# A change to a kernel

A Trainium2 kernel in raw Bass. Each change is traced through the code before it is run; then its result is given, and at the end why.

## The inputs

The reference program's inputs, by name, type and shape:

~~~text
L0_attn_x: float32 [8, 512, 128]
L0_attn_Wq: float32 [1024, 128]
L0_attn_Wk: float32 [1024, 128]
L0_attn_Wv: float32 [1024, 128]
L0_attn_Wo: float32 [128, 1024]
L0_attn_bo: float32 [128]
L0_attn_q_scale: float32 [16, 1, 64]
L0_attn_k_scale: float32 [16, 1, 64]
L0_ffn_proj_w: float32 [8, 128]
L0_ffn_proj_b: float32 [8]
L0_ffn_expert_bias: float32 [8]
L0_ffn_fc1_w: float32 [8, 256, 128]
L0_ffn_fc1_b: float32 [8, 256]
L0_ffn_fc2_w: float32 [8, 128, 256]
L0_ffn_fc2_b: float32 [8, 128]
L0_ffn_sh1_w: float32 [512, 128]
L0_ffn_sh1_b: float32 [512]
L0_ffn_sh2_w: float32 [128, 512]
L0_ffn_sh2_b: float32 [128]
L0_c: float32 [8, 128]
L0_wmod: float32 [128, 768]
~~~

## The kernel

This version passes the check below. Parts that the changes do not touch are left out, as marked.

~~~python
from contextlib import ExitStack
import concourse.bass as bass
from concourse import mybir
P = 128
ALU = mybir.AluOpType
ACT = mybir.ActivationFunctionType
AX = mybir.AxisListType
F32 = mybir.dt.float32
F32R = mybir.dt.float32r
I32 = mybir.dt.int32
U32 = mybir.dt.uint32
LN_EPS = 1e-5
# ... lines 13 to 21 left out
def after(engine, semaphore, value):
    if not (isinstance(value, int) and value <= 0):
        engine.wait_ge(semaphore, value)
def rsqrt_guess(nc, out, half, x, done):
    nc.vector.tensor_scalar(half, x, -0.5, None, ALU.mult)
    nc.vector.tensor_scalar(out.bitcast(I32), x.bitcast(I32), -0.5, RSQRT_MAGIC, ALU.mult, ALU.add).then_inc(done, 1)
def rsqrt_newton(nc, pool, out, half, tmp, c15, step, done):
    for k in range(3):
        if k:
            pool.wait_ge(step, done + 4 * k)
        nc.gpsimd.tensor_tensor(tmp, out, out, ALU.mult).then_inc(step, 1)
        pool.wait_ge(step, done + 4 * k + 1)
        nc.gpsimd.tensor_tensor(tmp, tmp, half, ALU.mult).then_inc(step, 1)
        pool.wait_ge(step, done + 4 * k + 2)
        nc.gpsimd.tensor_tensor(tmp, tmp, c15, ALU.add).then_inc(step, 1)
        pool.wait_ge(step, done + 4 * k + 3)
        nc.gpsimd.tensor_tensor(out, out, tmp, ALU.mult).then_inc(step, 1)
NEWTON_OPS = 12
def adaln_attention_moe(nc, x, Wq, Wk, Wv, Wo, bo, q_scale, k_scale, proj_w, proj_b, expert_bias,
                        fc1_w, fc1_b, fc2_w, fc2_b, sh1_w, sh1_b, sh2_w, sh2_b, c, wmod, out):
    B, N, C = x.shape
    H, DH = q_scale.shape[0], q_scale.shape[2]
    E, EH = fc1_b.shape
    SH = sh1_b.shape[0]
    NT = N // P
    HP = H // 2
    TT = B * NT
# ... lines 49 to 51 left out
    assert C == P and DH == 64 and N == 512 and HP % 4 == 0 and EH == 2 * P and SH % P == 0
    x_tok = x.rearrange("b (t p) c -> p (b t) c", p=P)
    out_tok = out.rearrange("b (t p) c -> b p t c", p=P)
    with ExitStack() as whole:
        whole.enter_context(nc.allow_non_contiguous_dma(reason="a few small vectors go on partitions"))
        def alloc(scope):
            def sb(name, shape, dt=F32):
                return scope.enter_context(nc.sbuf_tensor(name, shape, dt))
            def pb(name, shape=(P, 512)):
                return scope.enter_context(nc.psum_tensor(name, list(shape), F32))
            def sem(name):
                return scope.enter_context(nc.semaphore(name))
            return sb, pb, sem
        sb, pb, sem = alloc(whole)
        x1_all = sb("x1_all", [P, TT, C])
# ... lines 67 to 73 left out
        bank = [pb(f"bank{i}") for i in range(8)]
        with ExitStack() as scope:
            sb, pb, sem = alloc(scope)
            wqkv_h = sb("wqkv_h", [P, 3, H * DH], F32R)
            wqkv_l = sb("wqkv_l", [P, 3, H * DH], F32R)
# ... lines 79 to 84 stand in the diff
                raw_o = sb("raw_o", [P, H * DH])
                wmod_sb = sb("wmod_sb", [P, 6 * C])
# ... lines 87 to 97 left out
                s_small = sem("s_small")
# ... lines 99 to 101 left out
                s_wl = sem("s_wl")
                s_exp = sem("s_exp")
# ... lines 104 to 124 stand in the diff
                        for n in range(4):
                            pe.wait_ge(s_w[n], 16)
                            for half in range(2):
                                for r in range(4):
                                    chunk = 4 * half + r
                                    src = raw[:, n, chunk] if n < 3 else raw_o[:, chunk * P:(chunk + 1) * P]
                                    last = nc.tensor.transpose(bank[2 * n + half][:, r * P:(r + 1) * P], src, ident[:])
                                last.then_inc(s_wt, 1)
                        pe.wait_ge(s_silu, 3)
                        pe.wait_ge(s_wl, 1)
                        for v in range(6):
                            last = nc.tensor.matmul(bank[0][:, v * B:(v + 1) * B], wmod_sb[:, v * C:(v + 1) * C],
                                                    siluT[:], start=True, stop=True)
                        last.then_inc(s_mod, 1)
# ... lines 139 to 143 left out
                    def _(act):
                        act.dma_start(cT[:], c.rearrange("b c -> c b")).then_inc(s_mod_in, 16)
                        act.dma_start(wmod_sb[:], wmod).then_inc(s_mod_in, 16)
                        act.dma_start(bo_col[:], bo.rearrange("(c o) -> c o", o=1)).then_inc(s_small, 16)
                        act.dma_start(sh2b_col[:], sh2_b.rearrange("(c o) -> c o", o=1)).then_inc(s_small, 16)
                        for h in range(2):
                            act.dma_start(qs_col[h * DH:(h + 1) * DH, :],
                                          q_scale.rearrange("(hp two) o d -> two d (hp o)", two=2)[h]).then_inc(s_small, 16)
                            act.dma_start(ks_col[h * DH:(h + 1) * DH, :],
                                          k_scale.rearrange("(hp two) o d -> two d (hp o)", two=2)[h]).then_inc(s_small, 16)
                        act.dma_start(projT[:], proj_w.rearrange("e c -> c e")).then_inc(s_small, 16)
                        act.dma_start(projb_row[:], proj_b.partition_broadcast(P)).then_inc(s_small, 16)
                        act.wait_ge(s_mod_in, 32)
                        nc.scalar.activation(eT[:], cT[:], ACT.Exp, scale=-1.0).then_inc(s_exp, 1)
                        for j in range(8):
                            act.wait_ge(s_wt, j + 1)
                            nc.scalar.activation(weight_part((wqkv_h, wo_h), j // 2, j % 2), bank[j][:],
                                                 ACT.Copy).then_inc(s_wh, 1)
                    @block.vector
                    def _(dve):
                        dve.wait_ge(s_exp, 1)
                        nc.vector.tensor_scalar(eT[:], eT[:], 1.0, None, ALU.add).then_inc(s_silu, 1)
                        dve.wait_ge(s_silu, 1)
# ... lines 167 to 177 stand in the diff
                        dve.wait_ge(s_mod, 1)
                        nc.vector.tensor_copy(mod_sb[:], bank[0][:, 0:6 * B]).then_inc(s_mc, 1)
# ... lines 180 to 182 left out
                        for v in (CA, CB):
                            nc.vector.tensor_scalar(modT[:, v], mod_sb[:, v * B:(v + 1) * B], 1.0, None, ALU.add)
                        for k, v in enumerate((GA, GB)):
                            nc.vector.tensor_scalar(signT[:, k], mod_sb[:, v * B:(v + 1) * B], 0.0, 2.0,
                                                    ALU.is_ge, ALU.mult).then_inc(s_mc, 1)
                            nc.vector.scalar_tensor_tensor(out=clampT[:, k], in0=mod_sb[:, v * B:(v + 1) * B],
                                                           scalar=-1.0, in1=mod_sb[:, v * B:(v + 1) * B],
                                                           op0=ALU.mult, op1=ALU.max).then_inc(s_mc, 1)
# ... lines 191 to 193 left out
                        for k, v in enumerate((GA, GB)):
                            nc.vector.scalar_tensor_tensor(out=modT[:, v], in0=signT[:, k], scalar=-1.0,
                                                           in1=clampT[:, k], op0=ALU.add, op1=ALU.mult).then_inc(s_mc, 1)
                        dve.wait_ge(s_mc, 8)
                        nc.vector.tensor_scalar(modT[:, GA_BO], modT[:, GA], bo_col[:], None, ALU.mult)
                        nc.vector.tensor_scalar(modT[:, GB_B2], modT[:, GB], sh2b_col[:], None, ALU.mult)
# ... lines 200 to 202 left out
            qk_tok = sb("qk_tok", [P, 2, NT, 2 * P])
            v_tok = sb("v_tok", [P, 4, NT, P])
            sq = sb("sq", [P, NT, 2 * P])
            ss = sb("ss", [P, NT * 4])
# ... lines 207 to 215 stand in the diff
            probsT = sb("probsT", [P, 2, 2, NT, N])
            neg_max = sb("neg_max", [P, S_TILES])
# ... lines 218 to 220 left out
            inv_row = sb("inv_row", [P, N])
            oT = sb("oT", [P, N])
# ... lines 223 to 237 stand in the diff
            pj_copied = sem("pj_copied")
            v_copied = sem("v_copied")
            sq_done = sem("sq_done")
# ... lines 241 to 248 stand in the diff
            qh_done = sem("qh_done")
            ql_done = sem("ql_done")
# ... lines 251 to 265 left out
            av_done = sem("av_done")
            o_done = sem("o_done")
# ... lines 268 to 278 stand in the diff
            y_done = sem("y_done")
            yT_ready = sem("yT_ready")
# ... lines 281 to 289 left out
            LAST = B - 1
            P_LAG = 3
            def over_batches(engine, batch):
                batch(0)
                with engine.Fori(1, LAST) as b:
                    batch(b)
                batch(LAST)
            def is_const(b, value):
                return isinstance(b, int) and b == value
            with nc.Block() as block:
                @block.sync
                def _(sp):
                    def stacks(u, hp):
                        sp.wait_ge(kl_done, u + 1)
                        for head in range(2):
# ... lines 305 to 308 left out
                            sp.dma_start(dst[own:own + DH].bitcast(F32), src[:, QH:QL:-1].bitcast(F32)).then_inc(there, 16)
                            sp.dma_start(dst[other:other + DH].bitcast(F32), src[:, QL:QH].bitcast(F32)).then_inc(there, 16)
                    def batch(b):
                        for hp in range(HP):
                            stacks(HP * b + hp, hp)
# ... lines 314 to 327 stand in the diff
                        nc.tensor.matmul(o, hT_h[:, toks], wqkv_l[:, :, cols], start=False, stop=False)
                        nc.tensor.matmul(o, hT_l[:, toks], wqkv_h[:, :, cols], start=False,
                                         stop=True).then_inc(pj_ready, 1)
                    def transpose_q(u, hp, *free):
# ... lines 332 to 334 left out
                        for t in range(NT):
                            last = nc.tensor.transpose(XT_BANK[:, t * P:(t + 1) * P], qk_tok[:, hp % 2, t, 0:P], ident[:])
                        last.then_inc(qt_ready, 1)
                    def transpose_k(u, hp):
                        pe.wait_ge(ql_done, u + 1)
                        for t in range(NT):
                            last = nc.tensor.transpose(XT_BANK[:, t * P:(t + 1) * P], qk_tok[:, hp % 2, t, P:2 * P], ident[:])
                        last.then_inc(kt_ready, 1)
# ... lines 343 to 354 left out
                    def transpose_probs(u, i):
                        pe.wait_ge(p_done, S_TILES * u + i + 1)
                        semaphore, count = {0: (t_dve, -1), 1: (t_dve, 0), 2: (t_dve, 1), 7: (t_dve, 2)}.get(i, (t_act, i - 2))
                        after(pe, semaphore, 4 * u + count)
                        for j in range(NT):
                            last = nc.tensor.transpose(T_BANK[i % 2][:, j * P:(j + 1) * P],
                                                       probs[:, i % 4, j * P:(j + 1) * P], ident[:])
                        last.then_inc(t_ready, 1)
                    def inverse_rows(u, hp, pj):
                        pe.wait_ge(wide_done, u + 1)
                        pe.wait_ge(v_copied, pj)
                        after(pe, r_copied, u)
                        for t in range(NT):
                            last = nc.tensor.transpose(PJ_BANK[:, t * P:(t + 1) * P],
                                                       inv_wide[:, t].rearrange("p h d -> p (h d)"), ident[:])
                        last.then_inc(r_ready, 1)
                    def weigh_values(u, hp, j):
# ... lines 372 to 375 left out
                        for head in range(2):
                            rows = slice(head * DH, (head + 1) * DH)
                            last = nc.tensor.matmul(O_BANK[rows, :], v_tok[:, hp % 4, j, rows],
                                                    probsT[:, hp % 2, head, j], start=(j == 0), stop=(j == NT - 1),
                                                    skip_group_check=True)
                        if j == NT - 1:
                            last.then_inc(av_done, 1)
                    def project_out(b, u, half):
# ... lines 384 to 386 left out
                        for hp in range(half * HP // 2, (half + 1) * HP // 2):
                            nc.tensor.matmul(M_BANK[:], wo_h[:, hp], oT_h[:, hp], start=(hp == 0), stop=False)
                            nc.tensor.matmul(M_BANK[:], wo_l[:, hp], oT_h[:, hp], start=False, stop=False)
                            last = nc.tensor.matmul(M_BANK[:], wo_h[:, hp], oT_l[:, hp], start=False, stop=(hp == HP - 1))
                        if half == 1:
                            last.then_inc(y_ready, 1)
                    def transpose_y(b):
                        pe.wait_ge(y_done, b + 1)
                        for t in range(NT):
                            last = nc.tensor.transpose(M_BANK[:, t * P:(t + 1) * P], m_out[:, t * P:(t + 1) * P], ident[:])
                        last.then_inc(yT_ready, 1)
                    def transpose_ln(count, *free):
                        pe.wait_ge(hln_done, count)
                        for semaphore, value in free:
                            after(pe, semaphore, value)
                        for t in range(NT):
                            last = nc.tensor.transpose(M_BANK[:, t * P:(t + 1) * P], h_ln[:, t], ident[:])
                        last.then_inc(hlnT_ready, 1)
                    def router(b, u):
                        pe.wait_ge(h2_done, b + 1)
                        after(pe, kl_done, u)
                        for t in range(NT):
                            last = nc.tensor.matmul(M_BANK[:, t * E:(t + 1) * E], m_out[:, t * P:(t + 1) * P], projT[:],
                                                    start=True, stop=True)
                        last.then_inc(z_ready, 1)
                    def slot(b, hp, main=True, tail=True):
                        u = HP * b + hp
                        front_a = main and not (is_const(b, LAST) and hp + 2 >= HP)
                        front_b = main and not (is_const(b, LAST) and hp + 1 >= HP)
                        for i in range(S_TILES):
# ... lines 417 to 422 left out
                            if front_a and i < NT:
                                project(u + 2, (hp + 2) % HP, b + (hp + 2) // HP, i)
# ... lines 425 to 429 left out
                            if front_b and i == QT_AT:
                                side = {2: (x1_done, b), 4: (z_done, b), 5: (h1_done, b + 2)}
                                if is_const(b, LAST):
# ... lines 433 to 447 left out
                            if not is_const(b, LAST) and (hp, i) == H1T_AT and main:
                                transpose_ln(2 * b + 2, (kl_done, u + 2))
                    def batch(b):
# ... lines 451 to 459 stand in the diff
                    slot(B, 0, main=False)
                    for half in range(2):
                        project_out(LAST, HP * B, half)
                    transpose_y(LAST)
                    transpose_ln(2 * B, (x1_done, B))
# ... lines 465 to 476 stand in the diff
                            after(act, ss_done, 2 * u)
                        nc.scalar.activation(sq[:, t], qk_tok[:, hp % 2, t], ACT.Square).then_inc(sq_done, 1)
                    def high_q(u, hp):
# ... lines 480 to 482 left out
                        nc.scalar.activation(parts[:, QH], XT_BANK[:], ACT.Copy,
                                             scale=qk_scale[:, hp % HP:hp % HP + 1]).then_inc(qh_done, 1)
                    def high_k(u):
                        act.wait_ge(kt_ready, u + 1)
                        nc.scalar.activation(parts[:, KH], XT_BANK[:], ACT.Copy).then_inc(kh_done, 1)
# ... lines 488 to 495 left out
                    def copy_transposed(u, hp, i):
# ... lines 497 to 500 left out
                        nc.scalar.activation(probsT[:, hp % 2, head, :, t * P:(t + 1) * P],
                                             T_BANK[i % 2][:].rearrange("p (j q) -> p j q", j=NT),
                                             ACT.Copy).then_inc(t_act, 1)
                    def copy_inverse(u):
                        act.wait_ge(r_ready, u + 1)
                        after(act, o_done, u)
                        nc.scalar.activation(inv_row[:], PJ_BANK[:], ACT.Copy).then_inc(r_copied, 1)
                    def modulate1(b):
                        act.wait_ge(hlnT_ready, 2 * b if not isinstance(b, int) else max(2 * b, 1))
# ... lines 510 to 512 left out
                    def gate_y(b):
                        act.wait_ge(y_ready, b + 1)
                        act.wait_ge(mod2_done, b + 1)
                        act.wait_ge(hT_ready, b + 2 if not is_const(b, LAST) else LAST + 1)
                        nc.scalar.activation(m_out[:], M_BANK[:], ACT.Identity, scale=mod2[:, 0:1],
                                             bias=mod2[:, 1:2]).then_inc(y_done, 1)
                    def modulate2(b, count):
                        act.wait_ge(hlnT_ready, count)
                        nc.scalar.activation(m_out[:], M_BANK[:], ACT.Identity, scale=mod2[:, 2:3],
                                             bias=mod2[:, 3:4]).then_inc(h2_done, 1)
                    def keep_h2(b):
                        act.wait_ge(h2_done, b + 1)
                        nc.scalar.activation(h2_all[:, bass.ts(b, N)], m_out[:], ACT.Copy).then_inc(h2_kept, 1)
                    def slot(b, hp, main=True, tail=True):
                        u = HP * b + hp
                        front_a = main and not (is_const(b, LAST) and hp + 2 >= HP)
                        front_b = main and not (is_const(b, LAST) and hp + 1 >= HP)
                        for i in range(S_TILES):
# ... lines 531 to 535 left out
                            if front_a and i < NT:
                                copy_projection(u + 2, hp + 2, i)
# ... lines 538 to 541 left out
                            if front_a and i < NT:
                                square_projection(u + 2, hp + 2, i)
# ... lines 544 to 551 left out
                            if not is_const(b, LAST) and (hp, i) == (H1T_AT[0], H1T_AT[1] + 1) and main:
                                modulate1(b + 1)
                    def batch(b):
# ... lines 555 to 564 stand in the diff
                    slot(B, 0, main=False)
                    gate_y(LAST)
                    modulate2(LAST, 2 * B)
                    keep_h2(LAST)
                @block.vector
                def _(dve):
# ... lines 571 to 580 left out
                    def guess_norms(u):
                        dve.wait_ge(ss_max, u + 1)
                        rsqrt_guess(nc, rn[:], ss_half[:], ss[:], rn_guess)
                    def low_q(u, hp):
                        dve.wait_ge(qh_done, u + 1)
                        nc.vector.scalar_tensor_tensor(out=parts[:, QL], in0=XT_BANK[:],
                                                       scalar=qk_scale[:, hp % HP:hp % HP + 1],
                                                       in1=parts[:, QH].bitcast(F32), op0=ALU.mult,
                                                       op1=ALU.subtract).then_inc(ql_done, 1)
                    def low_k(u):
                        dve.wait_ge(kh_done, u + 1)
                        nc.vector.tensor_tensor(parts[:, KL], XT_BANK[:], parts[:, KH].bitcast(F32),
                                                ALU.subtract).then_inc(kl_done, 1)
# ... lines 594 to 607 left out
                    def normalise(u):
# ... lines 609 to 611 left out
                        nc.vector.tensor_tensor(oT[:], O_BANK[:], inv_row[:], ALU.mult).then_inc(o_done, 1)
                    def high_o(u, hp, b):
# ... lines 614 to 644 stand in the diff
                            last = nc.vector.tensor_copy(dst[:, k:k + 1], modT[:, v, bass.ts(b, 1)])
                        last.then_inc(done, 1)
# ... lines 647 to 650 left out
                    def low_h1(b):
                        dve.wait_ge(h1h_done, b + 1)
                        nc.vector.tensor_tensor(hT_l[:], m_out[:], hT_h[:].bitcast(F32), ALU.subtract).then_inc(hT_ready, 1)
                    def residual(b):
                        dve.wait_ge(yT_ready, b + 1)
                        rows = x1_all[:, bass.ts(b, NT)]
                        nc.vector.tensor_tensor(rows, M_BANK[:].rearrange("p (t c) -> p t c", t=NT), rows,
                                                ALU.add).then_inc(x1_done, 1)
                    def logits(b):
                        dve.wait_ge(z_ready, b + 1)
                        rows = z_all[:, bass.ts(b, NT)]
                        nc.vector.tensor_tensor(rows, M_BANK[:, 0:NT * E].rearrange("p (t e) -> p t e", t=NT),
                                                projb_row[:].unsqueeze(1).to_broadcast([P, NT, E]), ALU.add).then_inc(z_done, 1)
                    def slot(b, hp, main=True, tail=True):
                        u = HP * b + hp
                        front_a = main and not (is_const(b, LAST) and hp + 2 >= HP)
                        front_b = main and not (is_const(b, LAST) and hp + 1 >= HP)
                        for i in range(S_TILES):
# ... lines 669 to 677 stand in the diff
                                copy_transposed(u - 1, hp - 1, S_TILES - P_LAG + i)
                            if tail and i == 1:
# ... lines 680 to 694 left out
                            if not is_const(b, 0) and main:
                                if (hp, i) == (0, 5):
                                    take_mod(mod2, (GA, GA_BO, CB, SB), b - 1, mod2_done, (h2_done, b - 1))
# ... lines 698 to 723 stand in the diff
                                    low_h1(b + 1)
                    def batch(b):
# ... lines 726 to 736 stand in the diff
                        sum_squares(u, 0)
                        sum_squares(u, 1)
                        guard_squares(u)
# ... lines 740 to 755 stand in the diff
                    def normalise_qk(u, hp):
                        pool.wait_ge(rn_guess, u + 1)
                        rsqrt_newton(nc, pool, rn[:], ss_half[:], rn_t[:], c15.to_broadcast([P, NT * 4]), rn_step, NEWTON_OPS * u)
                        pool.wait_ge(rn_step, NEWTON_OPS * (u + 1))
                        qk = qk_tok[:, hp % 2].rearrange("p t (n d) -> p (t n) d", d=DH)
                        nc.gpsimd.tensor_tensor(qk, qk, rn[:].unsqueeze(2).to_broadcast([P, NT * 4, DH]),
                                                ALU.mult).then_inc(qn_done, 1)
                    def widen(u, hp):
# ... lines 764 to 766 left out
                        nc.gpsimd.tensor_tensor(inv_wide[:], src.unsqueeze(3).to_broadcast([P, NT, 2, DH]),
                                                c1.unsqueeze(2).unsqueeze(3).to_broadcast([P, NT, 2, DH]),
                                                ALU.mult).then_inc(wide_done, 1)
                    def low_o(u, hp):
# ... lines 771 to 788 stand in the diff
                            low_o(u - 1, hp - 1)
# ... lines 790 to 804 stand in the diff
            sb, pb, sem = alloc(scope)
            up_h = sb("up_h", [P, TILES, P], F32R)
# ... lines 807 to 810 left out
            b2_pad = sb("b2_pad", [P, C])
# ... lines 812 to 822 left out
            with ExitStack() as scope2:
# ... lines 824 to 871 left out
                before = rt_tile("before", (P, E, TT))
# ... lines 873 to 898 left out
                FIN_BANKS, COUNT_BANK = bank[4:7], bank[7]
# ... lines 900 to 906 left out
                with nc.Block() as block:
                    @block.sync
                    def _(sp):
                        sp.dma_start(ebias_row[:], expert_bias.partition_broadcast(P)).then_inc(s_bias, 16)
                        sp.dma_start(raw_up[:, 0:SHT], sh1_w.rearrange("(r p) c -> p r c", p=P)).then_inc(s_shared, 16)
                        sp.dma_start(raw_down[:, 0:SHT], sh2_w.rearrange("c (r h) -> c r h", h=P)).then_inc(s_shared, 16)
                        sp.dma_start(raw_up[:, SHT:], fc1_w.rearrange("e (r p) c -> p (e r) c", p=P)).then_inc(s_up, 16)
                        sp.dma_start(raw_down[:, SHT:].rearrange("p (e r) h -> p e (r h)", e=E),
                                     fc2_w.rearrange("e c h -> c e h")).then_inc(s_down, 16)
                        sp.dma_start(up_bias[:, 0:SHT], sh1_b.rearrange("(r p) -> p r", p=P)).then_inc(s_bias, 16)
                        sp.dma_start(up_bias[:, SHT:], fc1_b.rearrange("e (r p) -> p (e r)", p=P)).then_inc(s_bias, 16)
                        sp.wait_ge(s_zero, 2)
                        sp.dma_start(b2_pad[0:E, :], fc2_b).then_inc(s_bias, 16)
                        sp.wait_ge(s_bias, 64)
                        sp.wait_ge(gT2_copied, 1)
                        sp.dma_start(gate_scratch.rearrange("(h p) k -> p h k", p=P), gatesT[:]).then_inc(gT2_out, 16)
                        sp.wait_ge(gT2_out, 16)
                        sp.dma_start(gate_cols[0:E].rearrange("e (t k) -> e t k", k=P), scratch_rows).then_inc(gT2_in, 16)
                        sp.wait_ge(gT2_in, 16)
                    @block.gpsimd
                    def _(pool):
# ... lines 928 to 934 left out
                        def split_group(j):
                            pool.wait_ge(s_wh, 2 * j + 2)
                            dst, hi, full, _ = weight_group(j)
                            nc.gpsimd.tensor_tensor(dst, full, hi.bitcast(F32), ALU.subtract).then_inc(s_wl, 1)
# ... lines 939 to 956 left out
                    def _(pe):
                        def transpose_weights(j):
# ... lines 959 to 965 left out
                            for r in range(4):
                                last = nc.tensor.transpose(bank[j % 4][:, r * P:(r + 1) * P], raw[:, r], ident[:])
                            last.then_inc(s_wt, 1)
                        def count(m):
# ... lines 970 to 1015 left out
                        for h in range(TT * E // P):
                            last = nc.tensor.transpose(COUNT_BANK[:, h * P:(h + 1) * P],
# ... lines 1018 to 1157 left out
            H_BANK, Y_BANK, Z_BANK = bank[0:4], bank[4], bank[6]
# ... lines 1159 to 1178 left out
            with nc.Block() as block:
# ... lines 1180 to 1202 left out
                def _(pe):
# ... lines 1204 to 1220 left out
                    def back_to_tokens(b):
                        pe.wait_ge(yc_done, b + 1)
                        after(pe, out_done, b)
                        for t in range(NT):
                            last = nc.tensor.transpose(Z_BANK[:, t * P:(t + 1) * P], yT[:, t * P:(t + 1) * P], ident[:])
# ... lines 1226 to 1271 left out
                def _(dve):
# ... lines 1273 to 1280 left out
                    def take_mod3(b):
                        after(dve, yc_done, b)
                        for j, v in enumerate((GB, GB_B2)):
                            last = nc.vector.tensor_copy(mod3[:, j:j + 1], modT[:, v, bass.ts(b, 1)])
# ... lines 1285 to 1341 left out
~~~

## The check

Each version is built for the chip and then run in the instruction-level simulator with its race detector on. The run must end, and the outputs must be finite and agree with the reference within bounds. A version can fail by a data race, a semaphore race, a deadlock, NaN or inf, wrong values, a read of memory that it has not written, or a refusal by the build. The simulator fills memory that was never written with NaN and refuses most reads of bytes that still belong to an earlier tile.

## Change 1, to the kernel above

~~~diff
--- before.py
+++ after.py
@@ -79,6 +79,51 @@
             wo_h = sb("wo_h", [P, HP, C], F32R)
             wo_l = sb("wo_l", [P, HP, C], F32R)
             qk_scale = sb("qk_scale", [P, HP])
+            consts1 = sb("consts1", [P, 2])
+            c15, c1 = consts1[:, 0:1], consts1[:, 1:2]
+            h_ln = sb("h_ln", [P, NT, C])
+            stats = sb("stats", [P, NT, 6])
+            mean_var = sb("mean_var", [P, NT, 2])
+            var_eps = sb("var_eps", [P, NT])
+            var_half = sb("var_half", [P, NT])
+            rstd = sb("rstd", [P, NT])
+            rstd_t = sb("rstd_t", [P, NT])
+            st1_done = sem("st1_done")
+            ve_done = sem("ve_done")
+            ln_guess = sem("ln_guess")
+            ln_step = sem("ln_step")
+            hln_done = sem("hln_done")
+            hlnT_ready = sem("hlnT_ready")
+            s_const = sem("s_const")
+            x0_in = sem("x0_in")
+            x_in = sem("x_in")
+            def tile_of(b, t):
+                return x1_all[:, bass.ds(b * NT + t, 1)].rearrange("p o c -> p (o c)")
+            def tile_stats(b):
+                for t in range(NT):
+                    nc.vector.bn_stats(stats[:, t], tile_of(b, t)).then_inc(st1_done, 1)
+            def stats_there(dve, count):
+                dve.wait_ge(st1_done, (2 * NT) * count + NT)
+                after(dve, hln_done, count)
+            def aggregate(dve, count):
+                for t in range(NT):
+                    nc.vector.bn_aggr(mean_var[:, t], stats[:, t]).then_inc(st1_done, 1)
+                dve.wait_ge(st1_done, (2 * NT) * (count + 1))
+                after(dve, ln_step, NEWTON_OPS * count)
+                nc.vector.tensor_scalar(var_eps[:], mean_var[:, :, 1], LN_EPS, None, ALU.add).then_inc(ve_done, 1)
+            def guess_std(dve, count):
+                dve.wait_ge(ve_done, count + 1)
+                rsqrt_guess(nc, rstd[:], var_half[:], var_eps[:], ln_guess)
+            def inverse_std(pool, count):
+                pool.wait_ge(ln_guess, count + 1)
+                rsqrt_newton(nc, pool, rstd[:], var_half[:], rstd_t[:], c15.to_broadcast([P, NT]), ln_step, NEWTON_OPS * count)
+            def ln_rows(dve, b, count):
+                dve.wait_ge(ln_step, NEWTON_OPS * (count + 1))
+                after(dve, hlnT_ready, count)
+                for t in range(NT):
+                    last = nc.vector.tensor_scalar(h_ln[:, t], tile_of(b, t), mean_var[:, t, 0:1], rstd[:, t:t + 1],
+                                                   ALU.subtract, ALU.mult)
+                last.then_inc(hln_done, 1)
             with ExitStack() as scope0:
                 sb, pb, sem = alloc(scope0)
                 raw = sb("raw", [P, 3, HP, C])
@@ -104,21 +149,26 @@
                 s_silu = sem("s_silu")
                 s_mod = sem("s_mod")
                 s_mc = sem("s_mc")
-                s_x = sem("s_x")
                 with nc.Block() as block:
                     @block.sync
                     def _(sp):
                         for n, w in enumerate((Wq, Wk, Wv)):
                             sp.dma_start(raw[:, n], w.rearrange("(r p) c -> p r c", p=P)).then_inc(s_w[n], 16)
+                            if n == 0:
+                                sp.dma_start(x1_all[:, 0:NT], x_tok[:, 0:NT]).then_inc(x0_in, 16)
                         sp.dma_start(raw_o[:], Wo).then_inc(s_w[3], 16)
-                        sp.dma_start(x1_all[:], x_tok).then_inc(s_x, 16)
-                        sp.wait_ge(s_x, 16)
+                        sp.wait_ge(s_small, 8 * 16)
+                        sp.dma_start(x1_all[:, NT:], x_tok[:, NT:]).then_inc(x_in, 16)
                     @block.gpsimd
                     def _(pool):
                         nc.gpsimd.memset(ident[:], 0.0).then_inc(s_ident, 1)
                         pool.wait_ge(s_ident, 1)
                         nc.gpsimd.affine_select(out=ident[:], in_=ident[:], compare_op=ALU.not_equal, fill=1.0,
                                                 base=0, pattern=[[-1, P]], channel_multiplier=1).then_inc(s_ident, 1)
+                        nc.gpsimd.memset(c15, 1.5).then_inc(s_const, 1)
+                        nc.gpsimd.memset(c1, 1.0).then_inc(s_const, 1)
+                        pool.wait_ge(s_const, 2)
+                        inverse_std(pool, 0)
                     @block.tensor
                     def _(pe):
                         pe.wait_ge(s_ident, 2)
@@ -167,11 +217,18 @@
                         nc.vector.reciprocal(eT[:], eT[:]).then_inc(s_silu, 1)
                         dve.wait_ge(s_silu, 2)
                         nc.vector.tensor_tensor(siluT[:], eT[:], cT[:], ALU.mult).then_inc(s_silu, 1)
+                        dve.wait_ge(x0_in, 16)
+                        tile_stats(0)
+                        stats_there(dve, 0)
+                        aggregate(dve, 0)
+                        guess_std(dve, 0)
                         for j in range(8):
                             dve.wait_ge(s_wh, j + 1)
                             nc.vector.tensor_tensor(weight_part((wqkv_l, wo_l), j // 2, j % 2), bank[j][:],
                                                     weight_part((wqkv_h, wo_h), j // 2, j % 2).bitcast(F32),
                                                     ALU.subtract).then_inc(s_wl, 1)
+                            if j == 5:
+                                ln_rows(dve, 0, 0)
                         dve.wait_ge(s_small, 8 * 16)
                         nc.vector.scalar_tensor_tensor(out=qk_scale[:], in0=qs_col[:], scalar=float(DH) ** -0.5,
                                                        in1=ks_col[:], op0=ALU.mult, op1=ALU.mult)
@@ -207,9 +264,6 @@
             rn = sb("rn", [P, NT * 4])
             rn_t = sb("rn_t", [P, NT * 4])
             ss_half = sb("ss_half", [P, NT * 4])
-            consts1 = sb("consts1", [P, 2])
-            c15, c1 = consts1[:, 0:1], consts1[:, 1:2]
-            var_half = sb("var_half", [P, NT])
             parts = sb("parts", [P, 4, N], F32R)
             stack = sb("stack", [P, 2, 2, 3, N], F32R)
             probs = sb("probs", [P, 4, N])
@@ -223,15 +277,10 @@
             oT_h = sb("oT_h", [P, HP, N], F32R)
             oT_l = sb("oT_l", [P, HP, N], F32R)
             m_out = sb("m_out", [P, N])
-            h_ln = sb("h_ln", [P, NT, C])
-            stats = sb("stats", [P, NT, 6])
-            mean_var = sb("mean_var", [P, NT, 2])
-            var_eps = sb("var_eps", [P, NT])
-            rstd = sb("rstd", [P, NT])
-            rstd_t = sb("rstd_t", [P, NT])
             mod1 = sb("mod1", [P, 2])
             mod2 = sb("mod2", [P, 4])
             S_BANK, T_BANK, O_BANK, PJ_BANK = bank[0:3], bank[3:5], bank[5], bank[6]
+            FRONT_BANKS = bank[0:7] + bank[0:1]
             XT_BANK = M_BANK = bank[7]
             hT_ready = sem("hT_ready")
             pj_ready = sem("pj_ready")
@@ -241,8 +290,6 @@
             ss_done = sem("ss_done")
             ss_max = sem("ss_max")
             rn_guess = sem("rn_guess")
-            ln_guess = sem("ln_guess")
-            s_const = sem("s_const")
             rn_step = sem("rn_step")
             qn_done = sem("qn_done")
             qt_ready = sem("qt_ready")
@@ -268,11 +315,6 @@
             oh_done = sem("oh_done")
             ol_done = sem("ol_done")
             mod1_done = sem("mod1_done")
-            st1_done = sem("st1_done")
-            ve_done = sem("ve_done")
-            ln_step = sem("ln_step")
-            hln_done = sem("hln_done")
-            hlnT_ready = sem("hlnT_ready")
             h1_done = sem("h1_done")
             h1h_done = sem("h1h_done")
             y_ready = sem("y_ready")
@@ -314,14 +356,17 @@
                     over_batches(sp, batch)
                 @block.tensor
                 def _(pe):
-                    def project(u, hp, wb, t):
-                        if t == 0:
+                    def project(u, hp, wb, t, front=None):
+                        if front is not None:
+                            pe.wait_ge(hT_ready, 1)
+                            after(pe, v_copied, front + 1 - 7)
+                        elif t == 0:
                             pe.wait_ge(hT_ready, wb + 1)
                             after(pe, r_copied, u - 3)
                             after(pe, v_copied, NT * u)
                         else:
                             pe.wait_ge(v_copied, NT * u + t)
-                        o = PJ_BANK[:, 0:3 * P].rearrange("p (n c) -> p n c", n=3)
+                        o = (PJ_BANK if front is None else FRONT_BANKS[front])[:, 0:3 * P].rearrange("p (n c) -> p n c", n=3)
                         cols = slice(hp * P, (hp + 1) * P)
                         toks = slice(t * P, (t + 1) * P)
                         nc.tensor.matmul(o, hT_h[:, toks], wqkv_h[:, :, cols], start=True, stop=False)
@@ -451,9 +496,9 @@
                         for hp in range(HP):
                             slot(b, hp, tail=not (is_const(b, 0) and hp == 0))
                     transpose_ln(1)
-                    for hp in range(2):
+                    for w in range(2):
                         for t in range(NT):
-                            project(hp, hp, 0, t)
+                            project(w, w, 0, t, front=NT * w + t)
                     transpose_q(0, 0, (h1_done, 1))
                     transpose_k(0, 0)
                     over_batches(pe, batch)
@@ -465,12 +510,12 @@
                     router(LAST, 0)
                 @block.scalar
                 def _(act):
-                    def copy_projection(u, hp, t):
+                    def copy_projection(u, hp, t, bank=PJ_BANK):
                         act.wait_ge(pj_ready, NT * u + t + 1)
                         if t == 0:
                             after(act, av_done, u - 3)
-                        nc.scalar.activation(qk_tok[:, hp % 2, t], PJ_BANK[:, 0:2 * P], ACT.Copy).then_inc(pj_copied, 1)
-                        nc.scalar.activation(v_tok[:, hp % 4, t], PJ_BANK[:, 2 * P:3 * P], ACT.Copy).then_inc(v_copied, 1)
+                        nc.scalar.activation(qk_tok[:, hp % 2, t], bank[:, 0:2 * P], ACT.Copy).then_inc(pj_copied, 1)
+                        nc.scalar.activation(v_tok[:, hp % 4, t], bank[:, 2 * P:3 * P], ACT.Copy).then_inc(v_copied, 1)
                     def square_projection(u, hp, t):
                         act.wait_ge(pj_copied, NT * u + t + 1)
                         if t == 0:
@@ -555,10 +600,10 @@
                         for hp in range(HP):
                             slot(b, hp, tail=not (is_const(b, 0) and hp == 0))
                     modulate1(0)
-                    for hp in range(2):
+                    for w in range(2):
                         for t in range(NT):
-                            copy_projection(hp, hp, t)
-                            square_projection(hp, hp, t)
+                            copy_projection(w, w, t, FRONT_BANKS[NT * w + t])
+                            square_projection(w, w, t)
                     high_q(0, 0)
                     high_k(0)
                     over_batches(act, batch)
@@ -614,31 +659,6 @@
                         dve.wait_ge(o_done, u + 1)
                         after(dve, y_ready, b)
                         nc.vector.tensor_copy(oT_h[:, hp % HP], oT[:]).then_inc(oh_done, 1)
-                    def tile_of(b, t):
-                        return x1_all[:, bass.ds(b * NT + t, 1)].rearrange("p o c -> p (o c)")
-                    def tile_stats(b, count):
-                        for t in range(NT):
-                            nc.vector.bn_stats(stats[:, t], tile_of(b, t)).then_inc(st1_done, 1)
-                    def stats_there(count):
-                        dve.wait_ge(st1_done, (2 * NT) * count + NT)
-                        after(dve, hln_done, count)
-                    def aggregate(count):
-                        for t in range(NT):
-                            nc.vector.bn_aggr(mean_var[:, t], stats[:, t]).then_inc(st1_done, 1)
-                        dve.wait_ge(st1_done, (2 * NT) * (count + 1))
-                        after(dve, ln_step, NEWTON_OPS * count)
-                        nc.vector.tensor_scalar(var_eps[:], mean_var[:, :, 1], LN_EPS, None, ALU.add).then_inc(ve_done, 1)
-                    def guess_std(count):
-                        dve.wait_ge(ve_done, count + 1)
-                        rsqrt_guess(nc, rstd[:], var_half[:], var_eps[:], ln_guess)
-                    def ln_rows(b, count):
-                        dve.wait_ge(ln_step, NEWTON_OPS * (count + 1))
-                        after(dve, hlnT_ready, count)
-                        for t in range(NT):
-                            last = nc.vector.tensor_scalar(
-                                h_ln[:, t], tile_of(b, t),
-                                mean_var[:, t, 0:1], rstd[:, t:t + 1], ALU.subtract, ALU.mult)
-                        last.then_inc(hln_done, 1)
                     def take_mod(dst, cols, b, done, free):
                         after(dve, *free)
                         for k, v in enumerate(cols):
@@ -669,9 +689,9 @@
                             if main and not is_const(b, 0) and (hp, i) == (2, 5):
                                 dve.wait_ge(x1_done, b)
                             if main and not is_const(b, 0) and (hp, i) == (2, 6):
-                                stats_there(2 * b)
+                                stats_there(dve, 2 * b)
                             if main and not is_const(b, LAST) and (hp, i) == (3, 7):
-                                stats_there(2 * b + 1)
+                                stats_there(dve, 2 * b + 1)
                             if main:
                                 row_max(u, i)
                             if tail and i < P_LAG:
@@ -698,26 +718,26 @@
                                 if (hp, i) == YT_AT:
                                     residual(b - 1)
                                 if (hp, i) == (2, 5):
-                                    tile_stats(b - 1, 2 * b)
+                                    tile_stats(b - 1)
                                 if (hp, i) == (2, 6):
-                                    aggregate(2 * b)
+                                    aggregate(dve, 2 * b)
                                 if (hp, i) == (2, 7):
-                                    guess_std(2 * b)
+                                    guess_std(dve, 2 * b)
                                 if (hp, i) == (3, 5):
-                                    ln_rows(b - 1, 2 * b)
+                                    ln_rows(dve, b - 1, 2 * b)
                                 if (hp, i) == Z_AT:
                                     logits(b - 1)
                             if not is_const(b, LAST) and main:
                                 nth = 2 * b + 1
                                 if (hp, i) == (3, 6):
-                                    tile_stats(b + 1, nth)
+                                    tile_stats(b + 1)
                                     take_mod(mod1, (CA, SA), b + 1, mod1_done, (h1_done, b + 1))
                                 if (hp, i) == (3, 7):
-                                    aggregate(nth)
+                                    aggregate(dve, nth)
                                 if (hp, i) == (4, 0):
-                                    guess_std(nth)
+                                    guess_std(dve, nth)
                                 if (hp, i) == (4, 5):
-                                    ln_rows(b + 1, nth)
+                                    ln_rows(dve, b + 1, nth)
                                 if (hp, i) == (5, 5):
                                     high_h1(b + 1)
                                 if (hp, i) == (5, 6):
@@ -726,11 +746,6 @@
                         for hp in range(HP):
                             slot(b, hp, tail=not (is_const(b, 0) and hp == 0))
                     take_mod(mod1, (CA, SA), 0, mod1_done, (h1_done, 0))
-                    tile_stats(0, 0)
-                    stats_there(0)
-                    aggregate(0)
-                    guess_std(0)
-                    ln_rows(0, 0)
                     high_h1(0)
                     low_h1(0)
                     for u in range(2):
@@ -740,16 +755,17 @@
                         guess_norms(u)
                     low_q(0, 0)
                     low_k(0)
+                    dve.wait_ge(x_in, 16)
                     over_batches(dve, batch)
                     slot(B, 0, main=False)
                     take_mod(mod2, (GA, GA_BO, CB, SB), LAST, mod2_done, (h2_done, LAST))
                     residual(LAST)
                     dve.wait_ge(x1_done, B)
-                    tile_stats(LAST, 2 * B - 1)
-                    stats_there(2 * B - 1)
-                    aggregate(2 * B - 1)
-                    guess_std(2 * B - 1)
-                    ln_rows(LAST, 2 * B - 1)
+                    tile_stats(LAST)
+                    stats_there(dve, 2 * B - 1)
+                    aggregate(dve, 2 * B - 1)
+                    guess_std(dve, 2 * B - 1)
+                    ln_rows(dve, LAST, 2 * B - 1)
                     logits(LAST)
                 @block.gpsimd
                 def _(pool):
@@ -771,18 +787,15 @@
                         pool.wait_ge(oh_done, u + 1)
                         nc.gpsimd.tensor_tensor(oT_l[:, hp % HP], oT[:], oT_h[:, hp % HP].bitcast(F32),
                                                 ALU.subtract).then_inc(ol_done, 1)
-                    def inverse_std(count):
-                        pool.wait_ge(ln_guess, count + 1)
-                        rsqrt_newton(nc, pool, rstd[:], var_half[:], rstd_t[:], c15.to_broadcast([P, NT]), ln_step, NEWTON_OPS * count)
                     def slot(b, hp, main=True, tail=True):
                         u = HP * b + hp
                         front_a = main and not (is_const(b, LAST) and hp + 2 >= HP)
                         if tail:
                             widen(u - 1, hp - 1)
                         if not is_const(b, 0) and main and hp == 3:
-                            inverse_std(2 * b)
+                            inverse_std(pool, 2 * b)
                         if not is_const(b, LAST) and main and hp == 4:
-                            inverse_std(2 * b + 1)
+                            inverse_std(pool, 2 * b + 1)
                         if front_a:
                             normalise_qk(u + 2, hp + 2)
                         if tail:
@@ -790,15 +803,11 @@
                     def batch(b):
                         for hp in range(HP):
                             slot(b, hp, tail=not (is_const(b, 0) and hp == 0))
-                    nc.gpsimd.memset(c15, 1.5).then_inc(s_const, 1)
-                    nc.gpsimd.memset(c1, 1.0).then_inc(s_const, 1)
-                    pool.wait_ge(s_const, 2)
-                    inverse_std(0)
                     for u in range(2):
                         normalise_qk(u, u)
                     over_batches(pool, batch)
                     slot(B, 0, main=False)
-                    inverse_std(2 * B - 1)
+                    inverse_std(pool, 2 * B - 1)
         TILES = SH // P + E * (EH // P)
         SHT = SH // P
         with ExitStack() as scope:
~~~

### Trace

1. Inventory, in the order of the diff.
- Before `scope0`: `consts1`, `h_ln`, `stats`, `mean_var`, `var_eps`, `var_half`, `rstd`, `rstd_t`, seven moved semaphores and the new `x0_in`, `x_in`. The LN helpers take the engine as an argument.
- First block, SP: `x` loads in two parts, `x1_all[:, 0:NT]` and `x1_all[:, NT:]`; `s_x` and its wait go.
- First block, Pool: the `c15`/`c1` memsets and `inverse_std(pool, 0)` move here.
- First block, DVE: statistics of batch 0 before the weight loop, `ln_rows` after j == 5.
- Attention scope: old allocations go, `FRONT_BANKS = bank[0:7] + bank[0:1]` is new.
- PE, ACT: the eight opening projections use `FRONT_BANKS[0..7]`.
- DVE, Pool: helpers and openings go, `dve.wait_ge(x_in, 16)` is new, calls get the engine.

2. Allocation and lifetime. Which scope owns the moved names? `sb, pb, sem = alloc(scope)` stands above them, and the rebind to `scope0` comes after. All of them therefore live through the attention block. The attention scope gains two semaphores and no SBUF bytes. In `scope0` the growth is `h_ln`, 4*128*4 = 2048 bytes, plus small vectors; the attention buffers that previously held these same bytes come with much larger ones (`stack` alone is 2*2*3*512*4 = 24576). No space question arises. The helpers capture no `sb` or `sem`, so the rebind cannot alter them.

3. The first part of x. SP issues `x1_all[:, 0:NT]` on `x0_in`; DVE executes `dve.wait_ge(x0_in, 16)` and then `tile_stats(0)`, reading tiles 0..3. One DMA raises `x0_in`, so 16 means all data landed. The combined `(b t)` dimension sliced at 0:NT is exactly batch 0 and has the source's shape.

4. The second part. SP waits `s_small` for 128. The increments on ACT: bo, sh2b, two loops of two, projT, projb = 8 DMAs, hence 128, the final value. ACT issues them before its first wait, so SP cannot be in a cycle. Nothing in the first block waits on `x_in`. The DMA may still be flying when the block ends: does anything reach tiles 4 and up early? Its destination is in `whole`, so freeing `scope0` does not reuse it, and the semaphore is not freed either. Its bytes are disjoint from tiles 0..3 that DVE reads. In the attention block the printed readers are DVE's `tile_of` and `residual`, in slots after `dve.wait_ge(x_in, 16)`; the opening `high_h1(0)`, `low_h1(0)` work from `m_out`/`hT`. That wait precedes `over_batches(dve, batch)`, so batch 0's `tile_stats(b + 1)` is covered.

5. Statistics by hand, count 0. Four `bn_stats` bring `st1_done` to 4; `stats_there` waits 4, and `hln_done` value 0 is skipped. Four `bn_aggr` bring 8; the wait is 8; `var_eps` raises `ve_done` to 1; `guess_std` waits 1 and raises `ln_guess` to 1 on the second instruction. `var_half` is written by the instruction before it on the same DVE queue, and the second reads only `var_eps`. The Pool read of `var_half` follows `ln_guess`, an increment from a later in-order DVE op.

6. Pool. `c15` and `c1` memsets reach `s_const` 2, waited before `inverse_std`. Newton waits 1,2,3, then 4,5,6,7, then 8..11, and ends at 12. `ident` is finished by `s_ident` 2 before all this, so PE is not delayed by it. `c1` is read by `widen` much later on Pool, after that same `s_const` wait. Could the first block deadlock? DVE stops at j == 5 for `ln_step` 12, which needs only Pool and `ln_guess`, already raised before the loop. PE needs `s_silu` 3 and `s_wl` 1, both raised earlier than that. No cycle.

7. `ln_rows(dve, 0, 0)` reads `mean_var` (past the wait for 8), `rstd` (past 12) and x; `hln_done` becomes 1. PE's `transpose_ln(1)` waits 1. The next use is count 1 in slot (3,6..7): `tile_stats(1)` overwrites `stats` after the aggregation was waited for; `stats_there(dve, 1)` waits 12 on `st1_done` = 8+4; `aggregate` waits 16 and `ln_step` 12; all match. Middle batch b=1: count 2 waits 20, reached by 16+4. The tail uses 2B-1 after count 2B-2, as the sequence requires.

8. Opening projections on PE. For front 0..6 the value `front + 1 - 7` is at most 0, so only `hT_ready` 1 holds; banks 0,1,2,3,4,5,6 are distinct. Front 7 uses bank 0 and waits `v_copied` 1. Are both ACT reads of bank 0 finished then? The first copy goes to `qk_tok`, the second raises `v_copied`; the Trainium skill says ScalarE's queue is strict FIFO, so the qk read precedes. Each output is 384 fp32 = 1536 bytes, inside one 2 KiB bank, with `start=True`. PE and ACT stay on different banks: copy n waits `pj_ready` n+1, and n=7 reads bank 0 after the final projection. Bank 7, used for `transpose_ln`, is absent from the list.

9. ACT side. Index `NT * w + t` equals the PE index for every pair, 0..7. `qk_tok[:, w % 2]` and `v_tok[:, w]` take separate places. `square_projection(1, 0)` waits `ss_done` 2, raised by DVE for u=0; PE no longer waits for each copy, which removes no condition needed by that square. The local parameter `bank` shadows only inside `copy_projection`, where the default `PJ_BANK` is already bound.

10. Hand-over of banks 0..6 to their regular roles. Might scores write `S_BANK` while ACT still reads front 7's bank 0? `high_k(0)` follows all eight copies on ACT; `low_k` waits `kh_done`; `kl_done` releases `stacks` for u=0, whose data any score needs. The score's own wait is in omitted lines, but the data it consumes is made only along this chain. `project(2, ..., t=0)` waits `v_copied` 8, which covers bank 6. `T_BANK` transposes need `p_done`, and `O_BANK` products come after those, both later still. `transpose_q(0, 0, (h1_done, 1))` writes bank 7 after `modulate1(0)` read it.

11. The block boundary. Are the weight banks of block one finished before front 1..6 overwrite them? DVE's last reads of banks 1..7 precede its end of block, and fronts need `hT_ready`, raised by DVE after those; the `mod_sb` copy of bank 0 is before that as well. ACT's reads precede too, through `s_wh` 8. Removed waits: only `s_x`, replaced by `x0_in` and `x_in`; `s_const` moved with its memsets.

12. Weighing. No fault found. The riskiest new access is PE's reuse of bank 0 for front 7, closed by `after(pe, v_copied, front + 1 - 7)`; next is the x DMA crossing the block boundary, closed by `dve.wait_ge(x_in, 16)`. Expected: the version passes.

Verdict before the run: it passes the check (chance of passing: 90 in 100).

### Result

The version passed the check.

## Why change 1 passed

A near version failed with a semaphore race:

~~~text
SemaphoreRace: SP (I-58) increments semaphore 107:x_in from 16 to 32 and is not ordered after DVE (I-179)'s wait for it >= 16, which can be met by SP (I-53) (incremented it to 16) and also by this update: on hardware the wait may pass after either.
~~~

From that version to this one:

~~~diff
--- before.py
+++ after.py
@@ -96,4 +96,5 @@
             hlnT_ready = sem("hlnT_ready")
             s_const = sem("s_const")
+            x0_in = sem("x0_in")
             x_in = sem("x_in")
             def tile_of(b, t):
@@ -155,5 +156,5 @@
                             sp.dma_start(raw[:, n], w.rearrange("(r p) c -> p r c", p=P)).then_inc(s_w[n], 16)
                             if n == 0:
-                                sp.dma_start(x1_all[:, 0:NT], x_tok[:, 0:NT]).then_inc(x_in, 16)
+                                sp.dma_start(x1_all[:, 0:NT], x_tok[:, 0:NT]).then_inc(x0_in, 16)
                         sp.dma_start(raw_o[:], Wo).then_inc(s_w[3], 16)
                         sp.wait_ge(s_small, 8 * 16)
@@ -217,5 +218,5 @@
                         dve.wait_ge(s_silu, 2)
                         nc.vector.tensor_tensor(siluT[:], eT[:], cT[:], ALU.mult).then_inc(s_silu, 1)
-                        dve.wait_ge(x_in, 16)
+                        dve.wait_ge(x0_in, 16)
                         tile_stats(0)
                         stats_there(dve, 0)
@@ -755,5 +756,5 @@
                     low_q(0, 0)
                     low_k(0)
-                    dve.wait_ge(x_in, 32)
+                    dve.wait_ge(x_in, 16)
                     over_batches(dve, batch)
                     slot(B, 0, main=False)
~~~

The easiest place to break was the split load of `x1_all`. SP sends batch 0 early and the rest later, and DVE needs batch 0 before `tile_stats(0)`. Here the first load raises only `x0_in`, and `dve.wait_ge(x0_in, 16)` can be met by it alone. The rest raises only `x_in`, waited as `dve.wait_ge(x_in, 16)` before `over_batches(dve, batch)`, where tiles 4 and up are first read.

The near version raised `x_in` with both loads and made DVE wait for 16 in the first block and 32 later. The message names SP (I-58), raising it from 16 to 32, and DVE (I-179)'s wait for 16. These are the load of `x1_all[:, NT:]`, the second of the two loads that raise `x_in`, and the wait before `tile_stats(0)`, the only wait for 16 on it. SP's `s_small` wait orders ACT's small loads before the second load. It orders neither the first load's completion nor DVE's wait.

The deciding rule is the message's: an increment that can also meet a wait must be ordered after it or after the increments that the wait counted. The Trainium skill's DMA page gives the chip's reason: two DMAs in flight on one semaphore can fill a count of 16 before the first has fully landed. A stale batch 0 there was not run.

The eight opening projections hold because only front 7 reuses a bank, bank 0, after `v_copied` reaches 1.

The trace in hindsight. The forecast was right. Step 3 decided it: "One DMA raises `x0_in`, so 16 means all data landed." Step 4 rightly added that nothing in the first block waits on `x_in`, though no step considered one shared semaphore.

Step 11 is false in "Removed waits: only `s_x`". The opening projections also lost their `v_copied` waits for 1 to 7, seven in all; only front 7's wait for 1 stands in their place. Step 9 had noted this loss.

Steps 9 and 10 rested partly on left-out lines, the `ss_done` increments and the score's own wait. The pass settles both for the checker, along with bank 0's reuse and the load crossing the block boundary.

To carry over. When one load is split into two DMAs and a consumer waits for the first part alone, check that no increment of the second DMA can meet that wait: either each part has its own semaphore or the second DMA is ordered after the wait or after the first DMA's completion.
